# A change to a kernel

A Trainium2 kernel in raw Bass. Each change is traced through the code before it is run; then its result is given, and at the end why.

## The inputs

From the reference program:

~~~python
kernel_name = 'mk_seq_preln_d1_jaxref_r4_f6ece6'
~~~

The reference program's inputs, by name, type and shape:

~~~text
L0_attn_x: float32 [2, 2048, 256]
L0_attn_W1q: float32 [256, 256]
L0_attn_b1q: float32 [256]
L0_attn_W2q: float32 [256, 256]
L0_attn_b2q: float32 [256]
L0_attn_W1k: float32 [256, 256]
L0_attn_b1k: float32 [256]
L0_attn_W2k: float32 [256, 256]
L0_attn_b2k: float32 [256]
L0_attn_W1v: float32 [256, 256]
L0_attn_b1v: float32 [256]
L0_attn_W2v: float32 [256, 256]
L0_attn_b2v: float32 [256]
L0_attn_ln_w: float32 [256]
L0_attn_ln_b: float32 [256]
L0_ffn_tile_sigs: float32 [8, 32]
L0_ffn_W: float32 [8, 256, 256]
L0_ffn_b: float32 [8, 256]
~~~

## The kernel

This version passes the check below. Parts that the changes do not touch are left out, as marked.

~~~python
from contextlib import ExitStack
import concourse.bass as bass
from concourse import mybir
F32 = mybir.dt.float32
F32R = mybir.dt.float32r
I32 = mybir.dt.int32
ALU = mybir.AluOpType
ACT = mybir.ActivationFunctionType
AX_X = mybir.AxisListType.X
P = 128
NB = 2
T = 2048
C = 256
KC = C // P
GT = 512
CH = GT // P
PER = T // GT
STEPS = NB * PER
LAST = STEPS - 1
NT = 8
DP = 32
EPS = 1e-5
INV_SCALE = float((C * 512) ** -0.5)
NJ = T // P
SHIFT, RSTD, PLACE = C, C + 1, C + 2
ROW = C + 16
DENSE = 2
SLOTS = NB * NJ - DENSE + NT - 1
FIRST = (STEPS - 2) * CH - NT + 1
EARLY = (STEPS - 1) * CH - NT + 1
AMID, INNER, MIDDLE, LATER = 1, 5, 8, 10
CLASSES = PER
NOWHERE = 2 * NB * T
FILLS = 14
WARM = (16, 2, 4)
SPLIT = ((0, 0), (0, 1), (1, 0))
Q, K, V = range(3)
SPLITS = PER * CH - 1
XR = 3
SIGNED, MATCHED, SLOTTED, ROUTED = 3, 9, 34, 41
NEAREST = float(3 << 22)
BELOW = 255 / 512
PARTS = 6
def mk_seq_kernel(nc, x, w1, w2, bias_cols, rows3, sigs2, ffn_w, ffn_b, pe, out):
    sorted_rows = nc.dram_tensor("sorted_rows", [SLOTS * P, ROW], F32, kind="Internal").ap()
# ... lines 46 to 48 left out
    with ExitStack() as ctx:
        def sb(name, shape, dt=F32):
            return ctx.enter_context(nc.sbuf_tensor(name, shape, dt))
        def ps(name):
            return ctx.enter_context(nc.psum_tensor(name, [P, 512], F32))
        def sem(name):
            return ctx.enter_context(nc.semaphore(name))
# ... lines 56 to 64 left out
        ident = sb("ident", [P, P])
# ... lines 66 to 70 left out
        xt = [reads.enter_context(nc.sbuf_tensor(f"xt{i}", [P, CH, C], F32)) for i in range(2)]
        reads.close()
        XB = 4
        xb_all = sb("xb", [P, XB, 2, C], F32R)
        xres = [sb(f"xres{i}", [P, CH, ROW]) for i in range(XR)]
        xn = sb("xn", [P, CH, C])
# ... lines 77 to 85 left out
        xnT = sb("xnT", [P, 2, KC, GT], F32R)
# ... lines 87 to 106 left out
        ring = [ps(f"ring{i}") for i in range(3)]
        sc_ps = ps("sc_ps")
        o_ps = [ps(f"o_ps{i}") for i in range(2)]
        s_ps = ps("s_ps")
        w_ps = ps("w_ps")
# ... lines 112 to 128 left out
        w1q_lo = sem("w1q_lo")
        warm_set = sem("warm_set")
        stat1 = sem("stat1")
        aggr1 = sem("aggr1")
        aggr_first = sem("aggr_first")
        var_first = sem("var_first")
        rstd_first = sem("rstd_first")
        xn_half = sem("xn_half")
        var1 = sem("var1")
        rstd1 = sem("rstd1")
        shift1 = sem("shift1")
        xn_done = sem("xn_done")
        res_done = sem("res_done")
        fill = sem("fill")
        xnT_hi = sem("xnT_hi")
        xnT_lo = sem("xnT_lo")
        gelu = sem("gelu")
        h_hi = sem("h_hi")
        h_lo_dve = sem("h_lo_dve")
        q_hi = sem("q_hi")
        q_lo = sem("q_lo")
        eye_set = sem("eye_set")
        k_hi = sem("k_hi")
        k_lo = sem("k_lo")
        v_sum = sem("v_sum")
        v_hi = sem("v_hi")
        v_lo = sem("v_lo")
        ktok_hi = sem("ktok_hi")
        ktok_lo = sem("ktok_lo")
        scores = sem("scores")
        sc_mask = sem("sc_mask")
        sc_hi = sem("sc_hi")
# ... lines 161 to 191 left out
        def carve(*dims):
            n, at = 1, carved[0]
            for d in dims:
                n *= d
            carved[0] += n
            assert carved[0] <= 4 * KC * C
            names = "abc"[:len(dims)]
            return w_flat[:, at:at + n].rearrange(f"p ({' '.join(names)}) -> p {' '.join(names)}",
                                                  **dict(zip(names, dims)))
# ... lines 201 to 234 left out
        hT = attention.enter_context(nc.sbuf_tensor("hT", [P, 6, 2, GT], F32R))
        peT = hT[0:2 * DP, 4:6].rearrange("p m a n -> p (m a n)")
        attention.close()
        H_ROWS = 6 * GT // ROW
        T_ROWS = 12 * GT // ROW
        ALL_ROWS = H_ROWS + T_ROWS
        REUSED = SLOTS - ALL_ROWS
        in_hT = sb("slot_rows", [P, T_ROWS, ROW])
        def row_buf(n):
            i = n % ALL_ROWS
            if i < H_ROWS:
                return in_h32[:, i * ROW:i * ROW + ROW]
            return in_hT[:, i - H_ROWS]
        LOADS = 8
        PAIRS = (SLOTS - AMID) // 2
        assert AMID + 2 * PAIRS == SLOTS
        def place(m):
            return m if m < LATER else LATER if m == PAIRS else m + 1
        def pair_t(p):
            if p < MIDDLE:
                return sc_ps if p < INNER else ring[1]
            return [ring[0], sc_ps, ring[1]][(p - MIDDLE) % 3]
        def pair_y(m):
            return w_ps if m < MIDDLE else [ring[2], w_ps, s_ps][(m - MIDDLE) % 3]
        def pair_xb(m, a):
            if m == PAIRS:
                return kT[:, 0].rearrange("p k n -> p (k n)")[:, a * GT:a * GT + GT]
            if m < MIDDLE:
                at = (m + 1) % 2 * 2
                return xb_all[:, at:at + 2].rearrange("p r a n -> p (r a n)")[:, a * GT:a * GT + GT]
            if m % XB < 2:
                return xnT[:, m % XB].rearrange("p k n -> p (k n)")[:, a * GT:a * GT + GT]
            return xb_all[:, m % XB * 2 - 4:m % XB * 2 - 2].rearrange("p r a n -> p (r a n)")[:, a * GT:a * GT + GT]
        def pair_rows(m):
            i = (AMID + 2 * m) % ALL_ROWS
            if i + 2 <= H_ROWS:
                return in_h32[:, i * ROW:i * ROW + 2 * ROW].rearrange("p (b d) -> p b d", b=2)
            if i >= H_ROWS and i + 2 <= ALL_ROWS:
                return in_hT[:, i - H_ROWS:i - H_ROWS + 2, :]
            return None
        kept = [sc_ps, w_ps, ring[2], sc_ps]
        def q_chunk(k, c):
            return [q_eye[:, k, c, 0, :], q_low[:, k, c, :]]
        def q_from(k, j):
            return [q_eye[:, k, j:CH, 0, :], q_low[:, k, j:CH, :]]
        off_at = [0, 3 * P, 5 * P]
        sc_off = ktok[:, :, :, :].rearrange("p a c d -> p a (c d)")
        sc_bank = [sc_ps[:, 0:4 * P], ring[2][:, 0:3 * P], ring[0][:, 0:2 * P], ring[0][:, 2 * P:3 * P]]
        last_o = [o_ps[0], o_ps[1], s_ps, o_ps[0]]
        def dense_rows(e):
            return xres[LAST % XR][:, CH - DENSE + e, :]
        rconst = sem("rconst")
        tiles_in = sem("tiles_in")
        rv = sem("rv")
        rp = sem("rp")
        tile_less = sem("tile_less")
        tile_set = sem("tile_set")
# ... lines 292 to 308 left out
        def alone(eng, gate):
            eng.sem_inc(gate, 1)
        def cols(c):
            return slice(c * P, (c + 1) * P)
        def splits_before(s, c):
            return SPLITS * (s // PER) + CH * (s % PER) + c
        def has_state(s, c):
            return s % PER > 0 or c > 0
        def tiles_turned(s):
            return min(s, 3) + max(0, min(s - 3, 1)) * 2 + max(0, s - 4)
        def state_kept(s, c):
            return s != LAST and (s % PER < PER - 1 or c < CH - 1)
        def sent_before(s):
            return [16 * (CH * len(range(i, s, XR)) - (DENSE if s > LAST and i == LAST % XR else 0))
                    for i in range(XR)]
        @block.sync
        def _(sp):
            def load_x(s):
                sp.dma_start(xt[s % 2][:, :, :], x_gbp[s // PER, s % PER]).then_inc(x_in[s % 2], 16)
            ffn_v = ffn_w.rearrange("t (k p) d -> p t k d", p=P)
            def load_tile(t):
                if t < 2:
                    sp.wait_ge(w_lo, 5)
                else:
                    sp.wait_ge(wf_t, t - 1)
                sp.dma_start(tile_stage[t % 2], ffn_v[:, t]).then_inc(tile_in[t % 2], 16)
# ... lines 335 to 358 left out
            def load_slot(n):
                if n >= LOADS:
                    sp.wait_ge(slot_in[n % LOADS], 16 * (n // LOADS))
                sp.dma_start(row_buf(n), slot_rows[n]).then_inc(slot_in[n % LOADS], 16)
            def rows_there(s):
                for i in range(XR):
                    sp.wait_ge(row_out[i], sent_before(s)[i])
# ... lines 366 to 369 left out
            rows_there(LAST - 1)
            sp.wait_ge(fill, FILLS * LAST + 10)
            for n in range(H_ROWS, SLOTS):
                if n == FIRST:
                    sp.wait_ge(fill, FILLS * LAST + 14)
                    rows_there(LAST)
                if n == EARLY:
# ... lines 377 to 388 left out
        def _(te):
            def mm3(o, lhs, rhs, start=True, stop=True, check=False):
                n = len(lhs)
                for k in range(n):
                    for i, (a, c) in enumerate(SPLIT):
                        last = te.matmul(o, lhs[k][a], rhs[k][c], start=start and k == 0 and i == 0,
                                         stop=stop and k == n - 1 and i == 2, skip_group_check=check)
                return last
            def wpair(m, k, n0, n1):
                return [w_sp[:, m, a, k, n0:n1] for a in range(2)]
            def kept_busy(n):
                for i in range(n):
                    te.matmul(ring[2][:, :], warm_r[:, 0:P], warm_r[:, :], start=True, stop=True)
            def first_transposes():
                te.wait_ge(xn_half, 1)
                for k in range(KC):
                    for c in range(2):
                        te.transpose(ring[k][:, cols(c)], xn[:, c, cols(k)], ident[:, :])
                kept_busy(WARM[1])
                te.wait_ge(xn_done, 1)
                for k in range(KC):
                    for c in range(2, CH):
                        last = te.transpose(ring[k][:, cols(c)], xn[:, c, cols(k)], ident[:, :])
                    last.then_inc(fill, 1)
            def front_transposes(s):
                te.wait_ge(xn_done, s + 1)
                te.wait_ge(v_sum, 2 * s)
                for k in range(KC):
                    for c in range(CH):
                        last = te.transpose(ring[k][:, cols(c)], xn[:, c, cols(k)], ident[:, :])
                    last.then_inc(fill, 1)
            tiles = []
            def tile_number():
                n = len(tiles)
                if n < SLOTS:
                    if n == 0:
                        te.wait_ge(tiles_in, 16)
                    tiles.append(te.value_load(tile_i[0:1, n:n + 1], min_val=0, max_val=(NT - 1) * C))
            def bank_free(s, m):
                te.wait_ge(h_lo_dve, PARTS * s + m + 1)
            def front_h(s, ms, first):
                for m in ms:
                    if 4 <= s < 8:
                        tile_number()
                        tile_number()
                    if m >= 3:
                        bank_free(s, m - 3)
                    elif m == 0 and s:
                        te.wait_ge(sc_mask, CH * s - 1)
                    if first and m == 0:
                        te.wait_ge(w1q_lo, 1)
                    elif first and m % 2 == 0:
                        te.wait_ge(w_lo, m // 2)
                    for k in range(KC):
                        if m == 0:
                            te.wait_ge(xnT_lo, 2 * s + 1 + k)
                        last = mm3(ring[(2 + m) % 3][:, :], [wpair(m // 2, k, m % 2 * P, m % 2 * P + P)],
                                   [[xnT[:, a, k, :] for a in range(2)]], start=k == 0, stop=k == KC - 1)
                    last.then_inc(fill, 1)
            def rests_made(s, which):
                te.wait_ge(h_lo_dve, PARTS * s + 2 * which + 2)
            def front_qk(s, which, first):
                rests_made(s, which)
                if first:
                    te.wait_ge(w_lo, 3 + which)
                for j in (2 * which, 2 * which + 1):
                    if j < 3:
                        bank_free(s, 3 + j)
                    else:
                        te.wait_ge(q_lo, 2 * s + 1)
                    mm3(ring[(8 + j) % 3][:, :], [wpair(3 + which, k, j % 2 * P, j % 2 * P + P) for k in range(KC)],
                        [[hT[:, 2 * which + k, a, :] for a in range(2)] for k in range(KC)]).then_inc(fill, 1)
            def front_v(s, first):
                rests_made(s, 2)
                if first:
                    te.wait_ge(w_lo, 5)
                for j in range(2):
# ... lines 466 to 469 left out
                    for c in (2 * j, 2 * j + 1):
                        last = mm3(ring[j][:, c % 2 * C:c % 2 * C + C],
                                   [[hT[:, 4 + k, a, cols(c)] for a in range(2)] for k in range(KC)],
                                   [wpair(5, k, 0, C) for k in range(KC)])
                    last.then_inc(fill, 1)
            def front_scores(s):
                te.wait_ge(q_lo, 2 * s + 2)
# ... lines 477 to 494 left out
            def back_chunk(s, c):
                back_state(s, c)
                back_scores(s, c)
# ... lines 498 to 518 left out
            def back_scores(s, c):
                if c == 0:
                    te.wait_ge(sc_lo, s + 1)
                mm3(o_ps[c % 2][:, 0:C], [[scT[:, a, cols(c)] for a in range(2)]],
                    [[vtok[:, a, c, :] for a in range(2)]], start=not has_state(s, c)).then_inc(o_ready, 1)
            def tile_weights(t):
                te.wait_ge(tile_set, t + 1)
                if t:
                    te.wait_ge(wf_lo, t)
                for k in range(KC):
                    for o in range(KC):
                        last = te.transpose(w_ps[:, k * C + o * P:k * C + o * P + P],
                                            tile_stage[t % 2][:, o, cols(k)], ident[:, :])
                last.then_inc(wf_t, 1)
            def route_scores():
                te.wait_ge(rv, SIGNED)
                te.wait_ge(table_in, 16)
                for j in range(NJ):
                    last = te.matmul(sc_ps[:, j * NT:j * NT + NT], peT[:, cols(j)], sgn_r[:, :],
                                     start=True, stop=True)
                last.then_inc(rp, 1)
            def route_counts():
                te.wait_ge(rv, MATCHED)
                te.wait_ge(rconst, 5)
                oh = onehot[:, :, :].rearrange("p t j -> p (t j)")
                te.matmul(sc_ps[:, 128:256], lower[:, :], oh, start=True, stop=True)
                te.matmul(sc_ps[:, 256:384], ones[:, :], oh, start=True, stop=True).then_inc(rp, 1)
            te.wait_ge(warm_set, 1)
            kept_busy(WARM[0])
            te.wait_ge(consts, 2)
            first_transposes()
            kept_busy(WARM[2])
            front_h(0, range(4), True)
            route_scores()
            front_h(0, (4, 5), True)
            front_qk(0, 0, True)
            front_qk(0, 1, True)
            route_counts()
            front_v(0, True)
            te.wait_ge(rv, MATCHED + 1)
            front_scores(0)
            def dense_products(e, g):
                i = NT // 2 * e + g
                if i == 0:
                    te.wait_ge(xb_lo, AMID + LATER + 1)
                if i < 2:
                    te.wait_ge(o_cen, CH * STEPS)
                else:
                    te.wait_ge(dense_done, 2 * (i - 1))
                mm3(o_ps[i % 2][:, :], [[pair_xb(PAIRS, a)[:, cols(2 * e + k)] for a in range(2)] for k in range(KC)],
                    [[wf[:, a, k, 2 * g * C:2 * g * C + 2 * C] for a in range(2)] for k in range(KC)]
                    ).then_inc(dense_ps, 1)
# ... lines 571 to 584 left out
            def last_state(c):
                if c == 0:
                    te.wait_ge(s_lo, splits_before(LAST, 0))
                i = CH * LAST + c
                if c < 2:
                    te.wait_ge(o_sq, i - 1)
                elif c == 3:
                    te.wait_ge(o_cen, i - 2)
                mm3(last_o[c][:, 0:C], [q_chunk(k, c) for k in range(KC)],
                    [[state[:, a, k * C:k * C + C] for a in range(2)] for k in range(KC)], stop=False)
            def last_out(c):
                if c == 0:
                    te.wait_ge(v_lo, 2 * STEPS)
                    te.wait_ge(off_lo, 3)
                    te.wait_ge(sc_lo, STEPS)
                pairs = []
                for j in range(c):
                    at = off_at[j] + (c - j - 1) * P
                    pairs.append([sc_off[:, a, at:at + P] for a in range(2)])
                pairs.append([scT[:, a, cols(c)] for a in range(2)])
                mm3(last_o[c][:, 0:C], pairs, [[vtok[:, a, j, :] for a in range(2)] for j in range(c + 1)], start=False
                    ).then_inc(o_ready, 1)
            def slot_transposes(n):
                te.wait_ge(xnb_done, n + 1)
                te.wait_ge(ones_set, 1)
                te.wait_ge(sc_lo, LAST)
                for k in range(KC):
                    last = te.transpose(sc_ps[:, cols(k)], xn[:, n % CH, cols(k)], ident[:, :])
                last.then_inc(xb_t, 1)
            def slot_products(n):
                te.wait_ge(xb_lo, n + 1)
                te.wait_ge(wf_lo, NT)
                mm3(w_ps[:, 0:C], [[xb_all[:, n % XB, a, cols(k)] for a in range(2)] for k in range(KC)],
                    [[wf[:, a, k, bass.ds(tiles[n], C)] for a in range(2)] for k in range(KC)]).then_inc(y_ps, 1)
# ... lines 619 to 746 left out
            pair_transposes(18)
            pair_products(16)
            pair_products(17)
            for g in range(1, NT // 2):
                dense_products(1, g)
        @block.scalar
        def _(act):
            act.dma_start(sig_in[:, :], sigs2).then_inc(sigs_in, 16)
            act.dma_start(b_cols[:, :, :].rearrange("p a k -> p (a k)"), bias_cols).then_inc(cols_in, 16)
            act.wait_ge(consts, 3)
            nc.scalar.activation(warm[:, :], half[:, 0:1], ACT.Gelu)
            def xnT_rounded(s):
                for k in range(KC):
                    act.wait_ge(fill, FILLS * s + 1 + k)
                    nc.scalar.copy(xnT[:, 0, k, :], ring[k][:, :]).then_inc(xnT_hi, 1)
            def hidden(s, m):
                act.wait_ge(fill, FILLS * s + 3 + m)
                full = ring[(2 + m) % 3][:, :]
                nc.scalar.activation(full, ring[(2 + m) % 3][:, :], ACT.Gelu,
                                     bias=b1c[:, m // 2, m % 2:m % 2 + 1]).then_inc(gelu, 1)
                act.wait_ge(gelu, 6 * s + m + 1)
                nc.scalar.copy(hT[:, m, 0, :], full).then_inc(h_hi, 1)
            def q_rounded(s, j):
                if j == 0:
                    act.wait_ge(o_ready, CH * s)
                act.wait_ge(fill, FILLS * s + 9 + j)
                nc.scalar.activation(q_eye[:, j, :, 0, :], ring[(8 + j) % 3][:, :].rearrange("p (c n) -> p c n", c=CH),
                                     ACT.Identity,
                                     bias=b2c[:, Q, j:j + 1]).then_inc(q_hi, 1)
            def k_rounded(s, j):
                act.wait_ge(fill, FILLS * s + 11 + j)
                nc.scalar.activation(kT[:, 0, j, :], ring[(10 + j) % 3][:, :], ACT.Identity,
                                     bias=b2c[:, K, j:j + 1]).then_inc(k_hi, 1)
            def v_rounded(s, j):
                act.wait_ge(v_sum, 2 * s + 1 + j)
                nc.scalar.copy(vtok[:, 0, 2 * j:2 * j + 2, :], v32[:, 2 * j:2 * j + 2, :]).then_inc(v_hi, 1)
            def scores_rounded(s):
                if s < LAST:
                    act.wait_ge(sc_mask, CH * s + CH)
                else:
                    act.wait_ge(diagonal, CH - 1)
                nc.scalar.copy(scT[:, 0, :], sc32[:, :]).then_inc(sc_hi, 1)
            def ktok_rounded(s, c):
                act.wait_ge(scores, CH * s + c + 1)
                nc.scalar.copy(ktok[:, 0, c, :], kept[c][:, P:P + C]).then_inc(ktok_hi, 1)
            def state_rounded(s, c):
                if state_kept(s, c):
                    act.wait_ge(s_ready, splits_before(s, c) + 1)
                    nc.scalar.copy(state[:, 0, :], s_ps[:, :]).then_inc(s_hi, 1)
            def out_squared(s, c):
                i = CH * s + c
                act.wait_ge(o_cen, i + 1)
                if s:
                    act.wait_ge(o_sq, i + 1 - CH)
                    act.wait_ge(var2, s)
                nc.scalar.activation(o_junk[:, c, :], o_ps[c % 2][:, 0:C], ACT.Square, accum_out=sq2[:, c:c + 1]
                                     ).then_inc(o_sq, 1)
            def lead_norm(s, cs):
                if cs[0] == 0:
                    act.wait_ge(shift1, s)
                    act.wait_ge(fill, FILLS * (s - 1) + 2)
                for c in cs:
                    last = nc.scalar.activation(xn[:, c, :], xt[s % 2][:, c, :], ACT.Identity, bias=sh1[:, c:c + 1],
                                                scale=rs1[:, c:c + 1])
                if cs[-1] == CH - 1:
                    last.then_inc(xn_done, 1)
            def tile_rounded(t):
                act.wait_ge(wf_t, t + 1)
                nc.scalar.copy(wf[:, 0, :, t * C:t * C + C], w_ps[:, :].rearrange("p (k n) -> p k n", k=KC)
                               ).then_inc(wf_hi, 1)
            act.wait_ge(w_in[0], 16)
            nc.scalar.copy(w_sp[:, 0, 0, :, :], w_stage[:, 0, :, :]).then_inc(w1q_hi, 1)
            xnT_rounded(0)
            act.wait_ge(cols_in, 16)
            for m in range(6):
                if m == 4:
                    act.wait_ge(rp, 1)
                hidden(0, m)
            act.wait_ge(blank_set, 2)
            act.dma_start(sorted_rows.rearrange("(n p) d -> p n d", p=P),
                          blank[:, :].unsqueeze(1).broadcast_to([P, SLOTS, ROW])).then_inc(blank_in, 16)
            q_rounded(0, 0)
            lead_norm(1, (0,))
            q_rounded(0, 1)
            lead_norm(1, (1,))
            k_rounded(0, 0)
            lead_norm(1, (2,))
            k_rounded(0, 1)
# ... lines 835 to 840 left out
            def row_norm(n, at):
                if n < SLOTS:
                    act.wait_ge(slot_in[n % LOADS], 16 * (n // LOADS) + 16)
                else:
                    act.wait_ge(shift3, STEPS + 1)
                r = row_buf(n) if n < SLOTS else dense_rows(n - SLOTS)
                nc.scalar.activation(xn[:, at % CH, 0:C - 1], r[:, 0:C - 1], ACT.Identity, bias=r[:, SHIFT:SHIFT + 1],
                                     scale=r[:, RSTD:RSTD + 1]).then_inc(xnb_done, 1)
            def slot_norm(n):
                act.wait_ge(fill, FILLS * LAST + 2)
                row_norm(n, n)
            def pair_norm(m):
                p = place(m)
                if p >= 2:
                    act.wait_ge(xb_t, AMID + p - 1)
                elif p == 1:
                    act.wait_ge(xb_t, AMID)
                for h in range(2):
                    row_norm(AMID + 2 * m + h, AMID + 2 * p + h)
            def pair_rounded(m):
                p = place(m)
                act.wait_ge(xb_t, AMID + p + 1)
                if 0 < m < MIDDLE:
                    act.wait_ge(y_ps, m)
                elif MIDDLE <= m < MIDDLE + 2:
                    act.wait_ge(fill, FILLS * LAST + 8)
                elif MIDDLE <= m < MIDDLE + XB:
                    act.wait_ge(y_ps, AMID + MIDDLE)
                elif 0 < m < PAIRS:
                    act.wait_ge(y_ps, AMID + m - XB + 1)
                nc.scalar.copy(pair_xb(m, 0), pair_t(p)[:, :]).then_inc(xb_hi, 1)
            def slot_rounded(n):
                act.wait_ge(xb_t, n + 1)
                act.wait_ge(res_done, STEPS)
                nc.scalar.copy(xb_all[:, n % XB, 0, :], sc_ps[:, 0:C]).then_inc(xb_hi, 1)
            def last_rounded(j):
                act.wait_ge(diagonal, (2, 1, 3)[j])
                w = (CH - 1 - j) * P
                nc.scalar.copy(sc_off[:, 0, off_at[j]:off_at[j] + w], sc_bank[j][:, P:P + w]).then_inc(off_hi, 1)
            for s in range(LAST - 1):
                xnT_rounded(s + 1)
# ... lines 882 to 976 left out
        def _(dve):
            def first_half(h):
                dve.wait_ge(x_in[0] if h else x_half, 16)
                for c in (2 * h, 2 * h + 1):
                    nc.vector.bn_stats(st1[:, c, :], xt[0][:, c, :]).then_inc(stat1, 1)
                dve.wait_ge(stat1, 2 * h + 2)
                alone(dve, gate_dve)
                for c in (2 * h, 2 * h + 1):
                    last = nc.vector.bn_aggr(mv1[:, c, :], st1[:, c, :])
                last.then_inc(aggr_first, 1)
                dve.wait_ge(aggr_first, h + 1)
                these = slice(2 * h, 2 * h + 2)
                nc.vector.tensor_scalar(ve1[:, these], mv1[:, these, 1], EPS, None, ALU.add).then_inc(var_first, 1)
            def first_norm(h):
                dve.wait_ge(rstd_first, h + 1)
                for c in (2 * h, 2 * h + 1):
                    last = nc.vector.tensor_scalar(xn[:, c, :], xt[0][:, c, :], mv1[:, c, 0:1], rs1[:, c:c + 1],
                                                   ALU.subtract, ALU.mult)
                last.then_inc(xn_done if h else xn_half, 1)
            def lead_stat(s):
                dve.wait_ge(x_in[s % 2], 16 * (s // 2 + 1))
                for c in range(CH):
                    nc.vector.bn_stats(st1[:, c, :], xt[s % 2][:, c, :]).then_inc(stat1, 1)
            def lead_var(s):
                dve.wait_ge(stat1, CH * s + CH)
                alone(dve, gate_dve)
                if s > 1:
                    dve.wait_ge(shift1, s - 1)
                for c in range(CH):
                    last = nc.vector.bn_aggr(mv1[:, c, :], st1[:, c, :])
                last.then_inc(aggr1, 1)
            def xnT_rest(s):
                for k in range(KC):
                    dve.wait_ge(xnT_hi, 2 * s + 1 + k)
                    nc.vector.tensor_tensor(xnT[:, 1, k, :], ring[k][:, :], xnT[:, 0, k, :].bitcast(F32),
                                            ALU.subtract).then_inc(xnT_lo, 1)
            def h_rest(s, m):
                dve.wait_ge(h_hi, 6 * s + m + 1)
                nc.vector.tensor_tensor(hT[:, m, 1, :], ring[(2 + m) % 3][:, :], hT[:, m, 0, :].bitcast(F32),
                                        ALU.subtract).then_inc(h_lo_dve, 1)
            def q_rest(s, js=(0, 1)):
                for j in js:
                    dve.wait_ge(q_hi, 2 * s + 1 + j)
                    nc.vector.scalar_tensor_tensor(out=q_low[:, j], in0=ring[(8 + j) % 3][:, :].rearrange("p (c n) -> p c n", c=CH),
                                                   scalar=b2c[:, Q, j:j + 1], in1=q_eye[:, j, :, 0, :].bitcast(F32),
                                                   op0=ALU.add, op1=ALU.subtract).then_inc(q_lo, 1)
            def k_rest(s, j):
                dve.wait_ge(k_hi, 2 * s + 1 + j)
                nc.vector.scalar_tensor_tensor(out=kT[:, 1, j, :], in0=ring[(10 + j) % 3][:, :],
                                               scalar=b2c[:, K, j:j + 1], in1=kT[:, 0, j, :].bitcast(F32),
                                               op0=ALU.add, op1=ALU.subtract).then_inc(k_lo, 1)
            def chunk_rest(s, c):
                dve.wait_ge(ktok_hi, CH * s + c + 1)
                nc.vector.tensor_tensor(ktok[:, 1, c, :], kept[c][:, P:P + C], ktok[:, 0, c, :].bitcast(F32),
                                        ALU.subtract).then_inc(ktok_lo, 1)
                nc.vector.tensor_tensor(sc32[:, cols(c)], kept[c][:, 0:P], tril[:, :], ALU.mult).then_inc(sc_mask, 1)
            def v_biased(s, j):
                dve.wait_ge(fill, FILLS * s + 13 + j)
                nc.vector.tensor_tensor(v32[:, 2 * j:2 * j + 2, :], ring[j][:, :].rearrange("p (c d) -> p c d", c=2),
                                        b2v_row[:, :].unsqueeze(1).broadcast_to([P, 2, C]),
                                        ALU.add).then_inc(v_sum, 1)
            def scores_rest(s):
                dve.wait_ge(sc_hi, s + 1)
                nc.vector.tensor_tensor(scT[:, 1, :], sc32[:, :], scT[:, 0, :].bitcast(F32),
                                        ALU.subtract).then_inc(sc_lo, 1)
            def state_cleared():
                nc.vector.memset(s_ps[:, :], 0.0).then_inc(zeroed, 1)
            def state_rest(s, c):
                if state_kept(s, c):
                    dve.wait_ge(s_hi, splits_before(s, c) + 1)
                    nc.vector.tensor_tensor(state[:, 1, :], s_ps[:, :], state[:, 0, :].bitcast(F32),
                                            ALU.subtract).then_inc(s_lo, 1)
                    if s == PER - 1 and c == CH - 2:
                        dve.wait_ge(s_lo, SPLITS)
                        state_cleared()
            def out_centred(s, c):
                i = CH * s + c
                o = (last_o[c] if s == LAST else o_ps[c % 2])[:, 0:C]
                dve.wait_ge(o_ready, i + 1)
                if s < LAST:
                    nc.vector.tensor_tensor(cen[:, c, :], o, lnw_row[:, :], ALU.mult).then_inc(o_cen, 1)
                    return
                nc.vector.bn_stats(st2[:, c, :], o).then_inc(o_stat, 1)
            def last_aggregates(cs):
                dve.wait_ge(o_stat, cs[-1] + 1)
                alone(dve, gate_dve)
                for c in cs:
                    last = nc.vector.bn_aggr(mv2[:, c, :], st2[:, c, :])
                last.then_inc(o_aggr, 1)
            def last_centred(cs):
                dve.wait_ge(o_aggr, cs[0] // 2 + 1)
                for c in cs:
                    nc.vector.scalar_tensor_tensor(out=cen[:, c, :], in0=last_o[c][:, 0:C], scalar=mv2[:, c, 0:1],
                                                   in1=lnw_row[:, :], op0=ALU.subtract, op1=ALU.mult).then_inc(o_cen, 1)
            def x1_final(s, cs):
                if cs[0] == 0 or s == LAST:
                    dve.wait_ge(o_cen, CH * s + (CH if s < LAST else cs[-1] + 1))
                    dve.wait_ge(rstd2, s + 1 + (s == LAST) * (cs[0] // 2))
                    dve.wait_ge(res_done, s + 1)
                for c in cs:
                    nc.vector.scalar_tensor_tensor(out=xres[s % XR][:, c, 0:C], in0=cen[:, c, :],
                                                   scalar=rs2[:, c:c + 1], in1=xres[s % XR][:, c, 0:C],
                                                   op0=ALU.mult, op1=ALU.add).then_inc(x1_made, 1)
            def x1_stats(s, cs):
                dve.wait_ge(x1_made, CH * s + cs[-1] + 1)
                for c in cs:
                    last = nc.vector.bn_stats(st3[:, c, :], xres[s % XR][:, c, 0:C])
                last.then_inc(stat3, 1)
            def x1_var(s, cs):
# ... lines 1086 to 1094 left out
                if s == LAST:
                    dve.wait_ge(aggr3, part)
                    nc.vector.tensor_scalar(nm3[:, these], mv3[:, these, 0], -1.0, None, ALU.mult)
                    nc.vector.tensor_scalar(ve3[:, these], mv3[:, these, 1], EPS, None, ALU.add).then_inc(var3, 1)
            def tile_rest(t):
                dve.wait_ge(wf_hi, t + 1)
                nc.vector.tensor_tensor(wf[:, 1, :, t * C:t * C + C], w_ps[:, :].rearrange("p (k n) -> p k n", k=KC),
                                        wf[:, 0, :, t * C:t * C + C].bitcast(F32), ALU.subtract).then_inc(wf_lo, 1)
            done = [0]
            def link(ins):
                done[0] += 1
                ins.then_inc(rv, 1)
                dve.wait_ge(rv, done[0])
            def over_t(a):
                return a.unsqueeze(1).broadcast_to([P, NT, NJ])
            def over_j(a):
                return a.unsqueeze(2).broadcast_to([P, NT, NJ])
            def by_j(a):
                return a.rearrange("p t j -> p j t")
            def route_signs():
                dve.wait_ge(sigs_in, 16)
                link(nc.vector.tensor_scalar(sgn[:, 0, :], sig_in[:, :], 0.0, None, ALU.is_gt))
                link(nc.vector.tensor_scalar(sgn[:, 1, :], sig_in[:, :], 0.0, None, ALU.is_lt))
                link(nc.vector.tensor_tensor(sgn_r[:, :], sgn[:, 0, :], sgn[:, 1, :], ALU.subtract))
            def route_argmax():
                dve.wait_ge(rp, 1)
                dve.wait_ge(rconst, 6)
                link(nc.vector.tensor_copy(rsc[:, :, :], sc_ps[:, 0:NJ * NT].rearrange("p (j t) -> p t j", t=NT)))
                link(nc.vector.tensor_reduce(rmax[:, :], by_j(rsc[:, :, :]), AX_X, ALU.max))
                link(nc.vector.tensor_tensor(req[:, :, :], rsc[:, :, :], over_t(rmax[:, :]), ALU.is_ge))
                link(nc.vector.tensor_tensor(rcand[:, :, :], req[:, :, :], revt[:, :, :], ALU.mult))
                link(nc.vector.tensor_reduce(rbest[:, :], by_j(rcand[:, :, :]), AX_X, ALU.max))
                link(nc.vector.tensor_tensor(onehot[:, :, :], revt[:, :, :], over_t(rbest[:, :]), ALU.is_equal))
            def route_ranks():
                dve.wait_ge(rp, 2)
                link(nc.vector.tensor_copy(ranks[:, :, :, :].rearrange("p a t j -> p (a t j)"), sc_ps[:, 128:384]))
# ... lines 1131 to 1157 left out
            def route_chosen():
                link(nc.vector.tensor_tensor(
                    chosen[:, :, :, :],
                    sizes[:, 1:1 + 2 * CLASSES, :].unsqueeze(2).broadcast_to([P, 2 * CLASSES, NJ, NT]),
                    by_j(onehot[:, :, :]).unsqueeze(1).broadcast_to([P, 2 * CLASSES, NJ, NT]), ALU.mult))
                link(nc.vector.tensor_reduce(mine[:, 0:2 * CLASSES, :], chosen[:, :, :, :], AX_X, ALU.add))
            def route_slots():
                over_shape = [P, CLASSES - 1, NB, NJ]
                def per_class(i):
                    return mine[:, i:i + CLASSES - 1, :].unsqueeze(2).broadcast_to(over_shape)
# ... lines 1168 to 1180 left out
            def route_tables():
                link(nc.vector.tensor_scalar(past[:, :], ends[:, :, :].rearrange("p c t -> p (c t)"), row_no[:, 0:1], None,
                                             ALU.is_le))
                link(nc.vector.tensor_reduce(passed[:, :], past[:, :], AX_X, ALU.add))
                link(nc.vector.tensor_scalar(classes[:, :], passed[:, :], 1.0 / NT, -BELOW, ALU.mult, ALU.add))
                link(nc.vector.tensor_scalar(classes[:, :], classes[:, :], NEAREST, None, ALU.add))
                link(nc.vector.tensor_scalar(classes[:, :], classes[:, :], -NEAREST, float(-NT * C), ALU.add, ALU.mult))
                link(nc.vector.scalar_tensor_tensor(out=passed[:, :], in0=passed[:, :], scalar=float(C),
                                                    in1=classes[:, :], op0=ALU.mult, op1=ALU.add))
                link(nc.vector.tensor_copy(column[:, :], passed[:, :]))
                assert done[0] == ROUTED, done
            nc.vector.memset(warm_r[:, :].bitcast(F32), 1.0).then_inc(warm_set, 1)
            state_cleared()
            first_half(0)
            first_half(1)
            first_norm(0)
            first_norm(1)
            dve.wait_ge(w1q_hi, 1)
            nc.vector.tensor_tensor(w_sp[:, 0, 1, :, :], w_stage[:, 0, :, :], w_sp[:, 0, 0, :, :].bitcast(F32),
                                    ALU.subtract).then_inc(w1q_lo, 1)
            xnT_rest(0)
            route_signs()
            dve.wait_ge(w_in[3], 16)
            nc.vector.tensor_scalar(w_stage[:, 3, :, :], w_stage[:, 3, :, :], INV_SCALE, None,
                                    ALU.mult).then_inc(w_scaled, 1)
            h_rest(0, 0)
            dve.wait_ge(w_in[5], 16)
            nc.vector.tensor_reduce(w_mean[:, :], w_stage[:, 5, :, :], AX_X, ALU.add).then_inc(w_even, 1)
            h_rest(0, 1)
            dve.wait_ge(w_even, 1)
            nc.vector.tensor_scalar(w_mean[:, :], w_mean[:, :], -1.0 / C, None, ALU.mult).then_inc(w_even, 1)
            h_rest(0, 2)
            dve.wait_ge(w_even, 2)
            nc.vector.tensor_tensor(w_stage[:, 5, :, :], w_stage[:, 5, :, :],
                                    w_mean[:, :].unsqueeze(2).broadcast_to([P, KC, C]), ALU.add).then_inc(w_even, 1)
            dve.wait_ge(cols_in, 16)
# ... lines 1217 to 1246 left out
            def slot_rest(n):
                dve.wait_ge(xb_hi, n + 1)
                nc.vector.tensor_tensor(xb_all[:, n % XB, 1, :], sc_ps[:, 0:C],
                                        xb_all[:, n % XB, 0, :].bitcast(F32), ALU.subtract).then_inc(xb_lo, 1)
            def slot_out(n):
                dve.wait_ge(y_ps, n + 1)
                r = row_buf(n)[:, 0:C]
                nc.vector.tensor_tensor(r, w_ps[:, 0:C], r, ALU.add).then_inc(y_done, 1)
            def pair_rest(m):
                p = place(m)
                dve.wait_ge(xb_hi, AMID + p + 1)
                nc.vector.tensor_tensor(pair_xb(m, 1), pair_t(p)[:, :], pair_xb(m, 0).bitcast(F32),
                                        ALU.subtract).then_inc(xb_lo, 1)
            def pair_out(m):
                dve.wait_ge(y_ps, AMID + m + 1)
                y = pair_y(m)[:, :].rearrange("p (b c) -> p b c", b=2)
                r = pair_rows(m)
                if r is not None:
                    last = nc.vector.tensor_tensor(r[:, :, 0:C], y, r[:, :, 0:C], ALU.add)
                else:
                    for h in range(2):
                        r = row_buf(AMID + 2 * m + h)[:, 0:C]
                        last = nc.vector.tensor_tensor(r, y[:, h, :], r, ALU.add)
                last.then_inc(y_done, 1)
            def dense_out(e, t):
                i = NT // 2 * e + t // 2
                dve.wait_ge(dense_ps, i + 1)
                if t:
                    dve.wait_ge(dense_done, NT * e + t)
                j = NJ - DENSE + e
                nc.vector.scalar_tensor_tensor(out=dense_rows(e)[:, 0:C], in0=o_ps[i % 2][:, t % 2 * C:t % 2 * C + C],
                                               scalar=onehot[:, t, j:j + 1], in1=dense_rows(e)[:, 0:C],
                                               op0=ALU.mult, op1=ALU.add).then_inc(dense_done, 1)
            def dense_pair(e, g):
                dense_out(e, 2 * g)
                dense_out(e, 2 * g + 1)
            def last_masked(j):
                dve.wait_ge(scores, CH * LAST + (2, 1, 3, 3)[j])
                made = nc.vector.tensor_tensor(sc32[:, cols(j)], sc_bank[j][:, 0:P], tril[:, :], ALU.mult)
                if j != 2:
                    made.then_inc(diagonal, 1)
            def last_v_rest(j):
                dve.wait_ge(v_hi, 2 * LAST + 1 + j)
                nc.vector.tensor_tensor(vtok[:, 1, 2 * j:2 * j + 2, :], v32[:, 2 * j:2 * j + 2, :],
                                        vtok[:, 0, 2 * j:2 * j + 2, :].bitcast(F32), ALU.subtract).then_inc(v_lo, 1)
            def last_rest(j):
                dve.wait_ge(off_hi, (2, 1, 3)[j])
                at, w = off_at[j], (CH - 1 - j) * P
                nc.vector.tensor_tensor(sc_off[:, 1, at:at + w], sc_bank[j][:, P:P + w],
                                        sc_off[:, 0, at:at + w].bitcast(F32), ALU.subtract).then_inc(off_lo, 1)
            for s in range(LAST - 1):
                h_rest(s + 1, 0)
# ... lines 1299 to 1349 left out
            s = LAST - 1
            dve.wait_ge(fill, FILLS * LAST + 2)
            nc.vector.memset(xn[:, :, C - 1:C], 1.0).then_inc(ones_set, 1)
            h_rest(LAST, 0)
            x1_stats(s - 1, range(CH))
# ... lines 1355 to 1448 left out
        def _(pool):
            nc.gpsimd.memset(ident[:, :], 0.0).then_inc(consts, 1)
            pool.wait_ge(consts, 1)
            nc.gpsimd.affine_select(out=ident[:, :], in_=ident[:, :], compare_op=ALU.not_equal, fill=1.0, base=0,
# ... lines 1453 to 1460 left out
            def rstd_lead(s):
                pool.wait_ge(aggr1, s)
                nc.gpsimd.tensor_scalar(nm1[:, :], mv1[:, :, 0], -1.0, None, ALU.mult)
                nc.gpsimd.tensor_tensor(ve1[:, :], mv1[:, :, 1], eps[:, :], ALU.add).then_inc(var1, 1)
                pool.wait_ge(var1, s)
                nc.gpsimd.tensor_tensor(rs1[:, :], ve1[:, :], half[:, :], ALU.pow).then_inc(rstd1, 1)
                pool.wait_ge(rstd1, s)
                nc.gpsimd.tensor_tensor(sh1[:, :], nm1[:, :], rs1[:, :], ALU.mult).then_inc(shift1, 1)
            def residual(s):
                pool.wait_ge(x_in[s % 2], 16 * (s // 2 + 1))
                if s == 0:
                    pool.wait_ge(x_half, 16)
                if s >= XR:
                    pool.wait_ge(row_out[s % XR], sent_before(s)[s % XR])
                nc.gpsimd.iota(xres[s % XR][:, :, PLACE].bitcast(I32), [[P, CH]], base=s * GT, channel_multiplier=1)
                nc.gpsimd.tensor_tensor(xres[s % XR][:, :, 0:C], xt[s % 2][:, :, :],
                                        lnb_row[:, :].unsqueeze(1).broadcast_to([P, CH, C]),
                                        ALU.add).then_inc(res_done, 1)
            def v_rest(s):
                for j in range(2):
                    pool.wait_ge(v_hi, 2 * s + 1 + j)
                    nc.gpsimd.tensor_tensor(vtok[:, 1, 2 * j:2 * j + 2, :], v32[:, 2 * j:2 * j + 2, :],
                                            vtok[:, 0, 2 * j:2 * j + 2, :].bitcast(F32),
                                            ALU.subtract).then_inc(v_lo, 1)
            def rstd_out(s, cs=range(CH)):
                part, these = s + 1, slice(cs[0], cs[-1] + 1)
                if s < LAST:
                    pool.wait_ge(o_sq, CH * s + CH)
                    nc.gpsimd.tensor_scalar(ve2[:, :], sq2[:, :], 1.0 / C, EPS, ALU.mult, ALU.add).then_inc(var2, 1)
                else:
                    part = s + 1 + cs[0] // 2
                    pool.wait_ge(o_aggr, cs[0] // 2 + 1)
                    nc.gpsimd.tensor_tensor(ve2[:, these], mv2[:, these, 1], eps[:, these], ALU.add).then_inc(var2, 1)
                pool.wait_ge(var2, part)
                nc.gpsimd.tensor_tensor(rs2[:, these], ve2[:, these], half[:, these], ALU.pow).then_inc(rstd2, 1)
            def rstd_x1(s, cs=range(CH)):
                part, these = s + 1 + (s == LAST) * (cs[0] // 2), slice(cs[0], cs[-1] + 1)
                if s < LAST:
                    pool.wait_ge(aggr3, part)
                    nc.gpsimd.tensor_scalar(nm3[:, :], mv3[:, :, 0], -1.0, None, ALU.mult)
                    nc.gpsimd.tensor_tensor(ve3[:, :], mv3[:, :, 1], eps[:, :], ALU.add).then_inc(var3, 1)
                pool.wait_ge(var3, part)
                nc.gpsimd.tensor_tensor(xres[s % XR][:, these, RSTD], ve3[:, these], half[:, these], ALU.pow
                                        ).then_inc(rstd3, 1)
                pool.wait_ge(rstd3, part)
                nc.gpsimd.tensor_tensor(xres[s % XR][:, these, SHIFT], nm3[:, these], xres[s % XR][:, these, RSTD],
                                        ALU.mult).then_inc(shift3, 1)
            def rows_sorted(s, cs):
                pool.wait_ge(shift3, s + 1 + (s == LAST) * (cs[0] // 2))
                for c in cs:
                    at = slot_i[:, s // PER, CH * (s % PER) + c:CH * (s % PER) + c + 1]
                    pool.indirect_dma_start(out=sorted_rows, out_offset=bass.IndirectOffsetOnAxis(ap=at, axis=0),
                                            in_=xres[s % XR][:, c, :], in_offset=None).then_inc(row_out[s % XR], 16)
# ... lines 1514 to 1553 left out
            def tile_shifted(t):
                pool.wait_ge(tile_in[t % 2], 16 * (t // 2) + 16)
                w = tile_stage[t % 2]
                for o in range(KC):
                    nc.gpsimd.tensor_scalar(w[:, o, 0:C - 1], w[:, o, 0:C - 1], w[:, o, C - 1:C], None,
                                            ALU.subtract).then_inc(tile_less, 1)
                if t == 0:
                    pool.wait_ge(bias_in, 16)
                pool.wait_ge(tile_less, KC * t + KC)
                nc.gpsimd.tensor_copy(w[:, :, C - 1], bias_c[:, t, :]).then_inc(tile_set, 1)
            tile_shifted(0)
            def slots(ns):
                for n in ns:
                    pool.wait_ge(y_done, n + 1 if n < AMID else AMID + (n - AMID) // 2 + 1)
                    pool.indirect_dma_start(out=out_rows,
                                            out_offset=bass.IndirectOffsetOnAxis(
                                                ap=row_buf(n)[:, PLACE:PLACE + 1].bitcast(I32), axis=0),
                                            in_=row_buf(n)[:, 0:C], in_offset=None,
                                            bounds_check=NB * T - 1, oob_is_err=False).then_inc(sent[n >= REUSED], 16)
# ... lines 1573 to 1609 left out
def position_table(seq, dim):
    import math
    import numpy as np
    pos = np.arange(seq, dtype=np.float32)[:, None]
    step = np.arange(0, dim, 2, dtype=np.float32) * np.float32(-math.log(10000.0) / dim)
    angle = (pos * np.exp(step.astype(np.float64)).astype(np.float32)).astype(np.float64)
    table = np.zeros((seq, dim), dtype=np.float32)
    table[:, 0::2] = np.sin(angle)
    table[:, 1::2] = np.cos(angle)
    bits = np.ascontiguousarray(table.T).view(np.uint32)
    hi = ((bits + np.uint32(0x800)) & np.uint32(0xFFFFF000)).view(np.float32)
    return np.concatenate([hi, table.T - hi])
_INS = ['L0_attn_x', 'L0_attn_W1q', 'L0_attn_b1q', 'L0_attn_W2q', 'L0_attn_b2q', 'L0_attn_W1k', 'L0_attn_b1k',
        'L0_attn_W2k', 'L0_attn_b2k', 'L0_attn_W1v', 'L0_attn_b1v', 'L0_attn_W2v', 'L0_attn_b2v', 'L0_attn_ln_w',
        'L0_attn_ln_b', 'L0_ffn_tile_sigs', 'L0_ffn_W', 'L0_ffn_b']
def kernel(**inputs):
# ... lines 1626 to 1643 left out
    ap = {name: nc.dram_tensor(name, a.shape, _mybir.dt.from_np(a.dtype), kind="ExternalInput").ap()
          for name, a in arrays.items()}
    out = nc.dram_tensor("out_0_dram", (NB, T, C), F32, kind="ExternalOutput").ap()
# ... lines 1647 to 1651 left out
~~~

## The check

Each version is built for the chip and then run in the instruction-level simulator with its race detector on. The run must end, and the outputs must be finite and agree with the reference within bounds. A version can fail by a data race, a semaphore race, a deadlock, NaN or inf, wrong values, a read of memory that it has not written, or a refusal by the build. The simulator fills memory that was never written with NaN and refuses most reads of bytes that still belong to an earlier tile.

## Change 1, to the kernel above

~~~diff
--- before.py
+++ after.py
@@ -142,6 +142,9 @@
         fill = sem("fill")
         xnT_hi = sem("xnT_hi")
         xnT_lo = sem("xnT_lo")
+        half_fill = sem("half_fill")
+        half_hi = sem("half_hi")
+        half_lo = sem("half_lo")
         gelu = sem("gelu")
         h_hi = sem("h_hi")
         h_lo_dve = sem("h_lo_dve")
@@ -273,6 +276,7 @@
                 return in_hT[:, i - H_ROWS:i - H_ROWS + 2, :]
             return None
         kept = [sc_ps, w_ps, ring[2], sc_ps]
+        first_bank = [[sc_ps, w_ps], ring[0:2]]
         def q_chunk(k, c):
             return [q_eye[:, k, c, 0, :], q_low[:, k, c, :]]
         def q_from(k, j):
@@ -403,7 +407,8 @@
                 te.wait_ge(xn_half, 1)
                 for k in range(KC):
                     for c in range(2):
-                        te.transpose(ring[k][:, cols(c)], xn[:, c, cols(k)], ident[:, :])
+                        last = te.transpose(first_bank[0][k][:, cols(c)], xn[:, c, cols(k)], ident[:, :])
+                    last.then_inc(half_fill, 1)
                 kept_busy(WARM[1])
                 te.wait_ge(xn_done, 1)
                 for k in range(KC):
@@ -435,9 +440,7 @@
                         bank_free(s, m - 3)
                     elif m == 0 and s:
                         te.wait_ge(sc_mask, CH * s - 1)
-                    if first and m == 0:
-                        te.wait_ge(w1q_lo, 1)
-                    elif first and m % 2 == 0:
+                    if first and m % 2 == 0:
                         te.wait_ge(w_lo, m // 2)
                     for k in range(KC):
                         if m == 0:
@@ -445,6 +448,18 @@
                         last = mm3(ring[(2 + m) % 3][:, :], [wpair(m // 2, k, m % 2 * P, m % 2 * P + P)],
                                    [[xnT[:, a, k, :] for a in range(2)]], start=k == 0, stop=k == KC - 1)
                     last.then_inc(fill, 1)
+            def first_hidden():
+                te.wait_ge(w1q_lo, 1)
+                for h in range(2):
+                    these = slice(h * GT // 2, (h + 1) * GT // 2)
+                    for k in range(KC):
+                        if h == 0:
+                            te.wait_ge(half_lo, k + 1)
+                        else:
+                            te.wait_ge(xnT_lo, k + 1)
+                        last = mm3(ring[2][:, these], [wpair(0, k, 0, P)], [[xnT[:, a, k, these] for a in range(2)]],
+                                   start=k == 0, stop=k == KC - 1)
+                last.then_inc(fill, 1)
             def rests_made(s, which):
                 te.wait_ge(h_lo_dve, PARTS * s + 2 * which + 2)
             def front_qk(s, which, first):
@@ -548,7 +563,8 @@
             te.wait_ge(consts, 2)
             first_transposes()
             kept_busy(WARM[2])
-            front_h(0, range(4), True)
+            first_hidden()
+            front_h(0, (1, 2, 3), True)
             route_scores()
             front_h(0, (4, 5), True)
             front_qk(0, 0, True)
@@ -759,6 +775,15 @@
                 for k in range(KC):
                     act.wait_ge(fill, FILLS * s + 1 + k)
                     nc.scalar.copy(xnT[:, 0, k, :], ring[k][:, :]).then_inc(xnT_hi, 1)
+            def first_rounded():
+                for h in range(2):
+                    these = slice(h * GT // 2, (h + 1) * GT // 2)
+                    for k in range(KC):
+                        if h == 0:
+                            act.wait_ge(half_fill, k + 1)
+                        else:
+                            act.wait_ge(fill, k + 1)
+                        nc.scalar.copy(xnT[:, 0, k, these], first_bank[h][k][:, these]).then_inc(xnT_hi if h else half_hi, 1)
             def hidden(s, m):
                 act.wait_ge(fill, FILLS * s + 3 + m)
                 full = ring[(2 + m) % 3][:, :]
@@ -816,7 +841,7 @@
                                ).then_inc(wf_hi, 1)
             act.wait_ge(w_in[0], 16)
             nc.scalar.copy(w_sp[:, 0, 0, :, :], w_stage[:, 0, :, :]).then_inc(w1q_hi, 1)
-            xnT_rounded(0)
+            first_rounded()
             act.wait_ge(cols_in, 16)
             for m in range(6):
                 if m == 4:
@@ -1010,6 +1035,14 @@
                     dve.wait_ge(xnT_hi, 2 * s + 1 + k)
                     nc.vector.tensor_tensor(xnT[:, 1, k, :], ring[k][:, :], xnT[:, 0, k, :].bitcast(F32),
                                             ALU.subtract).then_inc(xnT_lo, 1)
+            def first_rest():
+                for h in range(2):
+                    these = slice(h * GT // 2, (h + 1) * GT // 2)
+                    for k in range(KC):
+                        dve.wait_ge(xnT_hi if h else half_hi, k + 1)
+                        nc.vector.tensor_tensor(xnT[:, 1, k, these], first_bank[h][k][:, these],
+                                                xnT[:, 0, k, these].bitcast(F32), ALU.subtract
+                                                ).then_inc(xnT_lo if h else half_lo, 1)
             def h_rest(s, m):
                 dve.wait_ge(h_hi, 6 * s + m + 1)
                 nc.vector.tensor_tensor(hT[:, m, 1, :], ring[(2 + m) % 3][:, :], hT[:, m, 0, :].bitcast(F32),
@@ -1198,7 +1231,7 @@
             dve.wait_ge(w1q_hi, 1)
             nc.vector.tensor_tensor(w_sp[:, 0, 1, :, :], w_stage[:, 0, :, :], w_sp[:, 0, 0, :, :].bitcast(F32),
                                     ALU.subtract).then_inc(w1q_lo, 1)
-            xnT_rest(0)
+            first_rest()
             route_signs()
             dve.wait_ge(w_in[3], 16)
             nc.vector.tensor_scalar(w_stage[:, 3, :, :], w_stage[:, 3, :, :], INV_SCALE, None,
~~~

### Trace

1. The diff, hunk by hunk.
 - Three semaphores are added: `half_fill`, `half_hi`, `half_lo`.
 - `first_bank = [[sc_ps, w_ps], ring[0:2]]` names four PSUM banks.
 - `first_transposes`: chunks 0 and 1 go to `sc_ps` (k=0) and `w_ps` (k=1), columns 0:256, with a `half_fill` increment per k.
 - `front_h`: the m==0 wait on `w1q_lo` is dropped, and `first and m % 2 == 0` alone now guards the `w_lo` wait.
 - `first_hidden` is new: it does the m=0 product of step 0 in two column halves of `ring[2]`, with one `fill` increment.
 - PE program: `front_h(0, range(4), True)` becomes `first_hidden()` and `front_h(0, (1, 2, 3), True)`.
 - `first_rounded` is new on ScalarE and replaces `xnT_rounded(0)`.
 - `first_rest` is new on VectorE and replaces `xnT_rest(0)`.

2. Semaphore names and number. `x_half`, `xn_half` and the tensor `half` are printed, and none equals a new name. Some definitions are left out, so an unseen equal name cannot be excluded, but no printed line uses one. Three more stay small against the 256 on the core, of which some are reserved, with roughly a hundred visible or implied.

3. `first_transposes` by hand. After `te.wait_ge(xn_half, 1)`, k=0 writes `sc_ps` columns 0:128 and 128:256, then `half_fill` is 1. k=1 writes `w_ps` likewise, then `half_fill` is 2. After `xn_done` 1, c=2,3 write `ring[0]` columns 256:512 (`fill` 1) and `ring[1]` columns 256:512 (`fill` 2). `last` is bound inside the inner loop before each use. Operands are fp32 from SBUF into an fp32 bank, as before, so the instruction form is legal.

4. Does anything else hold `sc_ps` or `w_ps` this early? VectorE's first work is the `warm_r` memset, `state_cleared()` on `s_ps`, and statistics in SBUF. `kept_busy` writes only `ring[2]`. ScalarE's warm activation goes to `warm`. GpSimd cannot access PSUM. Nothing printed touches either bank earlier.

5. `first_rounded`. h=0: `these` = 0:256. k=0 waits `half_fill` 1 and reads `sc_ps[:, 0:256]`; k=1 waits 2 and reads `w_ps[:, 0:256]`. h=1: `these` = 256:512. k=0 waits `fill` 1 and reads `ring[0][:, 256:512]`; k=1 waits `fill` 2 and reads `ring[1][:, 256:512]`. Every column read was written by step 3. Does any reader still want `ring[0][:, 0:256]` at step 0, now never written by a transpose? Both whole-bank readers of step 0, `xnT_rounded(0)` and `xnT_rest(0)`, are gone; the next reader of `ring[0]` is `hidden(0, 1)`, after the m=1 product fills all 512 columns.

6. `first_rest`. h=0 waits `half_hi` 1 and 2, subtracts `xnT[:, 0, k, 0:256]` from the same bank half, and raises `half_lo` to 1 and 2. h=1 waits `xnT_hi` 1 and 2 and raises `xnT_lo` to 1 and 2. Each instruction has one PSUM input and one SBUF input, with an SBUF output of the same [128, 256] shape. That satisfies the limit of one PSUM tensor input on VectorE.

7. Counter totals for later steps. `xnT_hi` and `xnT_lo` end step 0 at 2 each, as `2 * s + 1 + k` needs for s=1. `fill` gets 1, 2 from the transposes and 3 from `first_hidden`, then 4, 5, 6 for m=1,2,3. `hidden(0, 0)` waits `FILLS * 0 + 3 + 0` = 3. The total of 14 is kept. Each new semaphore is raised by one engine only and waited on by one, so no two sources can meet one wait.

8. Bank conflicts in the first half. The Trainium skill's PSUM page says any two engines in one bank and quadrant at once raise a collision.
 - `sc_ps`: PE writes, ScalarE reads after `half_fill` 1, VectorE reads after `half_hi` 1. By then PE is on `w_ps`, `ring[2]`, `ring[0]` or `ring[1]`.
 - `w_ps`: the same with count 2.
 - `ring[0]` right half: PE, then ScalarE after `fill` 1, then VectorE after `xnT_hi` 1.
 ScalarE and VectorE are always on successive banks of the chain, since VectorE waits for the copy of its own bank. Closed.

9. When are those banks next written by PE? m=1 writes `ring[0]` = `ring[(2+1)%3]`; `first_hidden` has waited `xnT_lo` 1 and 2, so VectorE has finished `ring[0]` and `ring[1]`, and ScalarE before it. m=2 writes `ring[1]`, covered by the same wait. `route_scores` writes `sc_ps`, and `first_hidden` has waited `half_lo` 1. Later uses of `w_ps` follow the wait on `half_lo` 2. Kept.

10. `first_hidden` operands. The hi weights and lo weights are covered by `te.wait_ge(w1q_lo, 1)`, because VectorE computes the low part after `w1q_hi`. h=0, k=0 reads `xnT[:, a, 0, 0:256]` after `half_lo` 1; k=1 after 2. h=1 reads columns 256:512 after `xnT_lo` 1 and 2. Meanwhile ScalarE and VectorE write only columns 256:512, disjoint from the PE's h=0 reads.

11. Does the dropped `w1q_lo` wait expose m=1? m=1 uses `wpair(0, k, 128, 256)`. `first_hidden` stands before it on the same queue, and its wait covers the full weight pair. The m=1 operands span all 512 columns of `xnT`: `half_lo` 2 and `xnT_lo` 2 were both waited. m=2 waits `w_lo` 1, m=4 waits `w_lo` 2, the same values as before. m=0 with `first` True is never called now.

12. Accumulation in `ring[2]`. h=0: k=0 starts the group, k=1 stops it. h=1: k=0 has `start` on columns 256:512. By the Trainium skill's PSUM page that clears the written bits of the whole 2 KiB bank, but not its data. Does a later matmul add to columns 0:256? The first half is finished before the second starts, and no further product lands there until m=3, which itself starts fresh after `bank_free(0, 0)`. So the sum of both k is intact in each half. `kept_busy(WARM[2])` writes the bank before, on the same engine, whose matmuls complete in program order, and is overwritten.

13. `ring[2]` against ScalarE: `hidden(0, 0)` reads all 512 columns and writes them back with Gelu after `fill` 3. PE's last write of m=0 carries that increment, and the h=0 products precede it in order.

14. Overwrite of `xn` by step 1: `lead_norm(1, (0,))` waits `fill` 2. The first-half transposes are earlier on PE than the one raising `fill` 2, and PE work completes in order. Closed.

15. Cycle search. VectorE: `xn_half`, `xn_done`, then waits `w1q_hi`. ScalarE: waits `w_in[0]`, raises `w1q_hi`, then waits `half_fill`. PE reaches `half_fill` after `xn_half` and needs `xn_done`, both raised before VectorE's first wait on ScalarE. PE then needs `w1q_lo`, raised before `first_rest`. `half_hi` needs `half_fill` only; `half_lo` needs `half_hi`. `route_signs`, needed by `route_scores`, comes after `first_rest`, which needs nothing from `first_hidden`. No cycle.

16. Weighing. The left-out parts of `front_v` and `front_scores` could wait on these counters, but totals are unchanged. The riskiest new access is the `start` of the second half in `ring[2]` beside finished partial results, closed by the loop order of h over k. Next is the use of `sc_ps` and `w_ps` before routing, closed by `te.wait_ge(half_lo, k + 1)`. No printed line gives a fault, so the forecast is that the version passes.

Verdict before the run: it passes the check (chance of passing: 91 in 100).

### Result

The version passed the check. It also gave the right result on a Trainium2 chip.

## Why change 1 passed

A near version failed with a data race:

~~~text
PsumBankConflict: PSUM bank conflict (core 0): Activation READ(ring0) and the earlier PE WRITE(ring0) both use PSUM bank 0, partitions 0-31, and nothing orders them: the earlier instruction is PE instruction #24 and engine Activation is only synchronized with PE instructions through #18.
Prior Instruction I-216 :  PE Matmult out=[dt.float32@ring0_set+384:[[512, 128], [1, 128]]] in=[dt.float32@ident_set:[[128, 128], [1, 128]], dt.float32@xn_set+768:[[1024, 128], [1, 128]]] start_tensor_calc=True stop_tensor_calc=True is_transpose=True tile_size=(128, 128) tile_position=(0, 0)  update:S[fill]++1
[cut]
~~~

From that version to this one:

~~~diff
--- before.py
+++ after.py
@@ -277,4 +277,5 @@
             return None
         kept = [sc_ps, w_ps, ring[2], sc_ps]
+        first_bank = [[sc_ps, w_ps], ring[0:2]]
         def q_chunk(k, c):
             return [q_eye[:, k, c, 0, :], q_low[:, k, c, :]]
@@ -407,5 +408,5 @@
                 for k in range(KC):
                     for c in range(2):
-                        last = te.transpose(ring[k][:, cols(c)], xn[:, c, cols(k)], ident[:, :])
+                        last = te.transpose(first_bank[0][k][:, cols(c)], xn[:, c, cols(k)], ident[:, :])
                     last.then_inc(half_fill, 1)
                 kept_busy(WARM[1])
@@ -783,5 +784,5 @@
                         else:
                             act.wait_ge(fill, k + 1)
-                        nc.scalar.copy(xnT[:, 0, k, these], ring[k][:, these]).then_inc(xnT_hi if h else half_hi, 1)
+                        nc.scalar.copy(xnT[:, 0, k, these], first_bank[h][k][:, these]).then_inc(xnT_hi if h else half_hi, 1)
             def hidden(s, m):
                 act.wait_ge(fill, FILLS * s + 3 + m)
@@ -1040,5 +1041,5 @@
                     for k in range(KC):
                         dve.wait_ge(xnT_hi if h else half_hi, k + 1)
-                        nc.vector.tensor_tensor(xnT[:, 1, k, these], ring[k][:, these],
+                        nc.vector.tensor_tensor(xnT[:, 1, k, these], first_bank[h][k][:, these],
                                                 xnT[:, 0, k, these].bitcast(F32), ALU.subtract
                                                 ).then_inc(xnT_lo if h else half_lo, 1)
~~~

The easiest place to break is `first_transposes`. After raising `half_fill`, PE goes on to write chunks 2 and 3 into `ring[0]` and `ring[1]`, waiting only on `xn_done`, which says nothing about the readers of the first half.

In the near version the first half also lay in `ring[k]`. ScalarE could read `ring[0][:, 0:256]` while PE transposed into `ring0` at +384, the write with `fill` in the message. The columns are disjoint but the bank is shared, and ScalarE had waited only for earlier PE work.

`first_bank = [[sc_ps, w_ps], ring[0:2]]` keeps this version right. The first-half transposes, the ScalarE copy and the VectorE subtraction all index `first_bank[0][k]`, so PE's next writes fall in other banks. ScalarE reads `ring[0]` and `ring[1]` only after `fill` 1 and 2. PE's next writer of `sc_ps` is `route_scores`, which follows the `half_lo` waits in `first_hidden`; m=1 and m=2 reuse `ring[0]` and `ring[1]` after the `xnT_lo` waits.

The deciding rule, that two engines in one bank and quadrant must be ordered even at different columns, is in the message and on the Trainium skill's PSUM page. This version also ran right on the chip; the near version's chip behaviour is not run.

The trace in hindsight. The forecast was right. Step 8 decided it: it listed the PE, ScalarE and VectorE uses of `sc_ps`, `w_ps` and `ring[0]` and noted that PE has moved to other banks while `sc_ps` and `w_ps` are read. Step 9 closed the later reuse. Step 8 overstates one point: ScalarE and VectorE are not "always on successive banks", since ScalarE waits only on PE in `first_rounded` and may run more than one bank ahead. They still never share a bank there, because VectorE waits for the copy of its own bank and each bank is copied once.

Step 10 is false in "ScalarE and VectorE write only columns 256:512". After `half_lo` 1 they may still be writing columns 0:256 of k=1; PE's k=0 product reads the other k slice, and k=1 waits for `half_lo` 2.

Step 2's "roughly a hundred" semaphores rests partly on left-out lines. Step 16 left `front_v` and `front_scores` open; the pass settles that doubt for this build and run.

To carry over. When a transfer through PSUM is split so that a reader starts after the first half, check whether the producer's second half writes the same bank and quadrant; disjoint columns do not separate two engines there, so it needs another bank or quadrant, or to be ordered, as by a wait.
